# A change to a kernel

A Trainium2 kernel in raw Bass. Each change is traced through the code before it is run; then its result is given, and at the end why.

## The inputs

From the reference program:

~~~python
kernel_name = 'mk_audio_tower_d2_tok_audfeat1024_r4_02861c'
~~~

The reference program's inputs, by name, type and shape:

~~~text
x: float32 [4, 128, 750]
L0_tok_W: float32 [256, 128]
L0_tok_b: float32 [256]
L0_attn_Wq: float32 [256, 256]
L0_attn_bq: float32 [256]
L0_attn_Wk: float32 [256, 256]
L0_attn_bk: float32 [256]
L0_attn_Wv: float32 [256, 256]
L0_attn_bv: float32 [256]
L0_attn_Wo: float32 [256, 256]
L0_attn_bo: float32 [256]
L0_ffn_w_router: float32 [256, 8]
L0_ffn_fc1_w: float32 [8, 256, 512]
L0_ffn_fc2_w: float32 [8, 256, 256]
L0_ffn_gate_w: float32 [256, 512]
L0_ffn_up_w: float32 [256, 512]
L0_ffn_down_w: float32 [512, 256]
L1_attn_Wq: float32 [512, 256]
L1_attn_Wkv_down: float32 [64, 256]
L1_attn_Wk_up: float32 [512, 64]
L1_attn_Wv_up: float32 [512, 64]
L1_attn_Wo: float32 [256, 512]
L1_ffn_W_fc: float32 [1024, 256]
L1_ffn_ln_w: float32 [1024]
L1_ffn_ln_b: float32 [1024]
L1_ffn_W_proj: float32 [256, 1024]
~~~

## The kernel

This version passes the check below. Parts that the changes do not touch are left out, as marked.

~~~python
from contextlib import ExitStack
import numpy as np
import concourse.bass as bass
from concourse import mybir
F32 = mybir.dt.float32
F32R = mybir.dt.float32r
I32 = mybir.dt.int32
U32 = mybir.dt.uint32
ALU = mybir.AluOpType
ACT = mybir.ActivationFunctionType
AX = mybir.AxisListType
B, C, T, D = 4, 128, 750, 256
TT = 125
NT = T // TT
NG = B * NT
KD = D // 128
E, I, ISH = 8, 256, 512
SLOT = 128
NSLOT = (2 * B * T - E) // SLOT + E
LH, HD, LAT = 8, 64, 64
PAIRS = LH // 2
FH = 1024
FB = FH // 128
BANK = 512
HALF = T // 2
GT = 3 * TT
NGR = NG // 3
GAMMA_EPS = 1e-6
HEAD_STEPS = 2 * NT
STEPS = PAIRS * HEAD_STEPS
ALPHA = 0.1
LN_EPS = 1e-5
MASKED = -1.0e30
RSQRT_SEED = 0x5F3759DF
NEWTON = 3
LN_CHAIN = 3 + 3 * NEWTON
def build(nc, a, out, stop="F"):
    with ExitStack() as ctx:
        def sb(name, shape, dt=F32):
            return ctx.enter_context(nc.sbuf_tensor(name, shape, dt))
        def sem(name):
            return ctx.enter_context(nc.semaphore(name))
        KB = 60 * 1024
# ... lines 44 to 47 left out
        def lay(start, *tensors):
            handles = []
            for name, shape, dt in tensors:
                handles.append(nc.alloc_sbuf_tensor_at(name, [128, *shape], dt, offset=start))
                start += (4 * int(np.prod(shape)) + 31) // 32 * 32
            return handles + [start]
# ... lines 54 to 128 left out
        before = sb("before", [128, TT])
# ... lines 130 to 155 left out
        xs_dram = nc.dram_tensor("xs_dram", [NSLOT * SLOT, D], F32, kind="Internal").ap()
        ys_dram = nc.dram_tensor("ys_dram", [NSLOT * SLOT, D], F32, kind="Internal").ap()
        PS = ctx.enter_context(nc.psum_tensor("PS", [128, 8 * BANK], F32))
        def bank(i, lo=0, hi=BANK, p0=0, p1=128):
            return PS[p0:p1, i * BANK + lo:i * BANK + hi]
# ... lines 161 to 188 left out
        bias_split, bias_mm, b_out_ready, h_biased2 = sem("bias_split"), sem("bias_mm"), sem("b_out_ready"), sem("h_biased2")
        lnx_seq, fx_ready, fx_turned, x_hi_ready, x_split = (sem("lnx_seq"), sem("fx_ready"), sem("fx_turned"),
                                                             sem("x_hi_ready"), sem("x_split"))
        fc_mm, gelu_ready, lnf_seq, norm_ready = sem("fc_mm"), sem("gelu_ready"), sem("lnf_seq"), sem("norm_ready")
        n_turned, n_hi_ready, n_split, proj_mm, h_out = (sem("n_turned"), sem("n_hi_ready"), sem("n_split"),
# ... lines 194 to 201 left out
        PROJECT_AT = {HEAD_STEPS * p + i + 1: (p, i) for p in range(PAIRS) for i in range(NT)}
        QUERY_AT = {7: (1, 0), 8: (1, 1), 11: (2, 0), 12: (2, 1), 21: (3, 0), 23: (3, 1), 36: (4, 0), 43: (4, 1)}
        TURN_AT = {31: 0, 32: 2, 33: 4}
        KEYS_AT = {34: 0, 35: 1}
        VALUES_AT = 44
        STATS_AT, CHAIN_AT, NORM_AT = (10, 11, 19), range(21, 21 + LN_CHAIN // 2), (27, 28, 29)
        CUTS = ((0, HALF), (HALF, T))
        BANKS = ((0, BANK), (BANK, T))
        passed = {"dve": sem("dve_passed"), "pool": sem("pool_passed")}
        passes = {"dve": 0, "pool": 0}
        def wait_apart(eng, name, s, value, times):
            eng.wait_ge(s, value)
            eng.sem_inc(passed[name], 1)
            passes[name] += times
        def rsqrt(dve, var, y, e, t, seq, at, steps=None):
            for k in range(LN_CHAIN) if steps is None else steps:
                if k and steps is None:
                    dve.wait_ge(seq, at + k)
                if k == 0:
# ... lines 221 to 229 left out
                else:
                    op = dve.scalar_tensor_tensor(y, t, 1.5, y, ALU.subtract, ALU.mult, reverse0=True)
                op.then_inc(seq, 1)
        LN_CALL = 2 * NT + LN_CHAIN
        R_CALL = 2 * NT + 3
        LNX_CALL = 6 + LN_CHAIN
        LNF_CALL = 9 + LN_CHAIN + 1
# ... lines 237 to 250 left out
        def _(sp):
            sp.dma_start(x_in[:, :, :], a["x"].rearrange("b c t -> c b t")).then_inc(x_loaded, 16)
            sp.dma_start(w_tok[:, :], a["tok_wT"]).then_inc(wA_loaded, 16)
            sp.dma_start(b_tok[0:TT, :], a["tok_b"].partition_broadcast(TT)).then_inc(wA_loaded, 16)
            for w, n in ((wq0, "wq0"), (wk0, "wk0"), (wv0, "wv0"), (wo0, "wo0")):
                sp.dma_start(w[:, :, :], a[n]).then_inc(wA_loaded, 16)
            sp.dma_start(bq0[:, :], a["bq0"]).then_inc(wA_loaded, 16)
            sp.dma_start(bk0[:, :], a["bk0"]).then_inc(wA_loaded, 16)
            sp.dma_start(bv0[0:TT, :], a["bv0"].partition_broadcast(TT)).then_inc(wA_loaded, 16)
            sp.dma_start(bo0[0:TT, :], a["bo0"].partition_broadcast(TT)).then_inc(wA_loaded, 16)
            sp.dma_start(router[:, :, :], a["router"]).then_inc(wM_loaded, 16)
            for w, n in ((gate, "gate"), (up, "up"), (down, "down")):
                sp.dma_start(w[:, :, :], a[n]).then_inc(wM_loaded, 16)
            sp.dma_start(fc1[:, :, :, :], a["fc1"]).then_inc(wM_loaded, 16)
            sp.dma_start(fc2[:, :, :, :], a["fc2"]).then_inc(wM_loaded, 16)
            sp.dma_start(wf_raw[:, :], a["wfcT"].rearrange("p k n -> p (k n)")).then_inc(wF_loaded, 16)
            sp.dma_start(wp_raw[:, :], a["wprojT"].rearrange("p k n -> p (k n)")).then_inc(wF_loaded, 16)
            sp.dma_start(ln_w[:, :], a["ln_w"]).then_inc(wF_loaded, 16)
            sp.dma_start(ln_b[:, :], a["ln_b"]).then_inc(wF_loaded, 16)
            sp.wait_ge(consts_m, 8)
            for j in range(NSLOT):
                sp.dma_start(xs_dram[j * SLOT:(j + 1) * SLOT, :], zeros[:, :]).then_inc(zeroed, 16)
            def load(j, p):
                sp.dma_start(xg[:, p, :], xs_dram[bass.ds(j * SLOT, SLOT), :]).then_inc(xg_loaded[p], 16)
            if stop != "A":
                sp.wait_ge(scattered, 16 * 2 * NG)
                sp.wait_ge(down_mm, NG)
                if stop not in "AM":
                    for w, n in ((wq1, "wq1"), (wk_up, "wk_up"), (wo1, "wo1")):
                        sp.dma_start(w[0:HD, :, :], a[n]).then_inc(wC_loaded, 16)
                    for o in range(2):
                        sp.dma_start(wv_up[0:HD, :, o * LAT:(o + 1) * LAT], a["wv_up"]).then_inc(wC_loaded, 16)
                for j in range(2):
                    load(j, j)
                with sp.Fori(1, NSLOT // 2) as i:
                    for p in range(2):
                        sp.wait_ge(xg_turned, 2 * i + p - 1)
                        load(2 * i + p, p)
            if stop not in "AM":
                sp.wait_ge(fc2_mm, NSLOT)
                for o in range(2):
                    sp.dma_start(w_kv[:, :, o * LAT:(o + 1) * LAT], a["wkvdT"]).then_inc(wC_loaded, 16)
            if stop == "F":
                with sp.Fori(0, NGR) as g:
                    sp.wait_ge(h_out, 3 * g + 3)
                    sp.dma_start(out.rearrange("b (t p) d -> p (b t) d", p=TT)[:, bass.ds(3 * g, 3), :],
                                 h[0:TT, bass.ds(3 * g, 3), :]).then_inc(stored, 16)
                sp.wait_ge(stored, 16 * NGR)
            if stop == "C":
                sp.wait_ge(h_lat, NT * (PAIRS * B + 1))
                sp.dma_start(out.rearrange("b (t p) d -> p (b t) d", p=TT), h[0:TT, 0:NG, :]).then_inc(stored, 16)
                sp.wait_ge(stored, 16)
            if stop in "AM":
                sp.wait_ge(h_attn if stop == "A" else h_moe, NG if stop == "A" else 2 * NG)
                sp.dma_start(out.rearrange("b (t p) d -> p (b t) d", p=TT), h[0:TT, 0:NG, :]).then_inc(stored, 16)
                sp.wait_ge(stored, 16)
        WA = 10 * 16
        @block.gpsimd
        def _(pool):
# ... lines 310 to 319 left out
            pool.iota(iota_e[:, :], pattern=[[1, E]], base=0, channel_multiplier=0,
                      allow_small_or_imprecise_dtypes=True).then_inc(consts_m, 1)
            pool.iota(iota_j[:, :], pattern=[[1, NSLOT]], base=0, channel_multiplier=0,
                      allow_small_or_imprecise_dtypes=True).then_inc(consts_m, 1)
            pool.iota(iota_c[:, :], pattern=[[SLOT, NG]], base=0, channel_multiplier=0,
                      allow_small_or_imprecise_dtypes=True).then_inc(consts_m, 1)
            pool.wait_ge(consts_m, 6)
            pool.memset(restart[:, :, 0:1], 0.0).then_inc(consts_m, 1)
# ... lines 328 to 369 left out
            def pick(b, n):
                pool.wait_ge(q_mm, 2 * (PAIRS * b + n + 1))
                pool.tensor_copy(w_qp[:, :, :], w_qk[:, (n + 1) % PAIRS, :, :]).then_inc(w_picked, 1)
# ... lines 373 to 400 left out
        def _(dve):
# ... lines 402 to 419 left out
            def dve_tok(b, t, at):
                dve.wait_ge(tok_mm, NT * b + t + 1)
                dve.tensor_tensor(h[0:TT, b * NT + t, :], bank(at, 0, D, 0, TT), b_tok[0:TT, :], ALU.add)\
                    .then_inc(h_tok, 1)
# ... lines 424 to 428 left out
            with dve.Fori(0, B) as b:
# ... lines 430 to 433 left out
                def dve_scores(i):
# ... lines 435 to 439 left out
                    dve.tensor_reduce(negmax[0:TT, i % 2:i % 2 + 1], bank(s, 0, n, 0, TT), AX.X, ALU.max,
                                      negate=True).then_inc(max_ready, 1)
                def dve_pT(i):
                    dve.wait_ge(p_turned, NT * b + i + 1)
                    src = bank(4, 0, (i + 1) * 128, 0, TT).rearrange("p (k q) -> p k q", q=128)[:, :, 0:TT]
                    dve.tensor_copy(pT[0:TT, i % 2, 0:i + 1, :], src).then_inc(pT_ready, 1)
                    dve.reciprocal(rinv[0:TT, i % 4:i % 4 + 1], rowsum[0:TT, i % 2:i % 2 + 1]).then_inc(rinv_ready, 1)
                def dve_h(i):
                    dve.wait_ge(wo_mm, NT * b + i + 1)
                    dve.wait_ge(h_biased, NT * b + i + 1)
                    dve.tensor_tensor(h[0:TT, b * NT + i, :], bank(7, D, 2 * D, 0, TT), h[0:TT, b * NT + i, :],
                                      ALU.add).then_inc(h_attn, 1)
# ... lines 452 to 481 left out
            MB = ISH // 128
            def dve_act_s(c, half, m):
                dve.wait_ge(silu_s_ready, MB * c + m + 1)
                dve.tensor_tensor(act_s[:, m, half * HALF:(half + 1) * HALF], silu_s[:, m % 2, :],
                                  bank(2 * (m % 3) + 1, 0, HALF), ALU.mult).then_inc(act_s_ready, 1)
            def dve_h_shared(c, b, half):
                for t in range(3):
                    dve.wait_ge(down_mm, 3 * c + t + 1)
                    hh = h[0:TT, b * NT + half * 3 + t, :]
                    dve.tensor_tensor(hh, bank(6 + t % 2, 0, D, 0, TT), hh, ALU.add).then_inc(h_shared, 1)
# ... lines 492 to 536 left out
            def step(ins):
                steps[0] += 1
                ins.then_inc(rows_step, 1)
                dve.wait_ge(rows_step, steps[0])
# ... lines 541 to 572 left out
            def dve_expert(j, p):
                dve.wait_ge(silu_ready, j + 1)
                dve.tensor_tensor(u[:, p, :], silu[:, p, :], bank(2 + p, I, 2 * I), ALU.mult).then_inc(u_ready, 1)
            def dve_uT(j, p):
                dve.wait_ge(u_turned, j + 1)
                dve.tensor_copy(uT[:, p, :, :], bank(4 + p, 0, KD * SLOT).rearrange("p (k q) -> p k q", k=KD))\
                    .then_inc(uT_ready, 1)
# ... lines 580 to 588 left out
            for c, w in enumerate((wf_raw, wp_raw)):
                dve.tensor_reduce(absum[:, c:c + 1], w[:, :], AX.X, ALU.add, apply_absolute_value=True)\
                    .then_inc(absum_ready, 1)
            dve.wait_ge(gamma_mm, 1)
# ... lines 593 to 620 left out
            def dve_k(b, c):
                lo, hi = CUTS[c]
                dve.wait_ge(kv_hi, 3 * b + c + 1)
                dve.tensor_tensor(k_lo[:, b % 2, lo:hi], bank(7, 0, hi - lo), k_hi[:, b % 2, lo:hi].bitcast(F32),
                                  ALU.subtract).then_inc(kv_ready, 1)
            def dve_v(b):
                dve.wait_ge(kv_hi, 3 * b + 3)
                dve.tensor_tensor(v_st[0:TT, :, LAT:2 * LAT],
                                  bank(7, 0, NT * LAT, 0, TT).rearrange("p (t l) -> p t l", l=LAT),
                                  v_st[0:TT, :, 0:LAT].bitcast(F32), ALU.subtract).then_inc(kv_ready, 1)
            def dve_q(b, p, c):
                lo, hi = CUTS[c]
                dve.wait_ge(q_hi, 4 * (PAIRS * b + p) + 2 * c + 2)
                for n in range(2):
                    own, other = ((0, 64), (64, 128))[::1 - 2 * n]
                    q = q_st[:, 2 * (p % 2) + n, lo:hi]
                    dve.tensor_tensor(q[other[0]:other[1], :], bank(7, 0, hi - lo, own[0], own[1]),
                                      q[own[0]:own[1], :].bitcast(F32), ALU.subtract).then_inc(q_ready, 1)
            def dve_max(g):
                dve.wait_ge(s1_mm, first + g + 1)
                dve.tensor_reduce(negmax[0:TT, g % 2:g % 2 + 1], bank(2 * (g % 2), 0, T, 0, TT), AX.X, ALU.max,
                                  negate=True).then_inc(max1_ready, 1)
            def dve_rinv(g):
                dve.wait_ge(probs1_ready, first + g + 1)
                dve.reciprocal(rinv1[0:TT, g % 2:g % 2 + 1], rowsum[0:TT, g % 2:g % 2 + 1]).then_inc(rinv1_ready, 1)
            def dve_lo(g):
                for c in range(2):
                    dve.wait_ge(p1_hi, 2 * (first + g) + c + 1)
                    src = bank(4 + c, 0, 3 * TT, 0, TT).rearrange("p (k q) -> p k q", q=TT)
                    dve.tensor_tensor(pT1[0:TT, g % 2, 3 * c:3 * c + 3, 1, :], src,
                                      pT1[0:TT, g % 2, 3 * c:3 * c + 3, 0, :].bitcast(F32), ALU.subtract)\
                        .then_inc(p1_ready, 1)
            def dve_o(g):
                t, n = g % NT, g // NT % 2
                dve.wait_ge(pv1_mm, first + g + 1)
                dve.tensor_reduce(o_T[:, n, t * TT:(t + 1) * TT],
                                  bank(6, 0, 2 * TT).rearrange("p (a q) -> p q a", a=2), AX.X, ALU.add)\
                    .then_inc(o_ready, 1)
            def dve_out(slot, b, i, at=7):
                dve.wait_ge(out1_mm, NT * slot + i + 1)
                hh = h[0:TT, b * NT + i, :]
                dve.tensor_tensor(hh, bank(at, 0, D, 0, TT), hh, ALU.add).then_inc(h_lat, 1)
# ... lines 663 to 687 left out
            layernorm(dve, 0, LN_CALL * (2 * B + 2), 1)
            first = 0
            for c in range(2):
                dve_k(0, c)
# ... lines 692 to 702 left out
            with dve.Fori(0, B) as b:
                first = STEPS * b
                for s in range(1, STEPS + 1):
                    dve_max(s + 3)
                    dve_rinv(s + 2)
                    dve_lo(s)
                    dve_o(s - 1)
                    if s in PROJECT_AT:
                        p, i = PROJECT_AT[s]
                        dve_out(PAIRS * b + p, b if p else (b + B - 1) % B, i)
                    dve_ln(b, s)
                    if s in QUERY_AT:
                        p, c = QUERY_AT[s]
                        dve_q(b, p, c)
                    if s in KEYS_AT:
                        dve_k(b + 1, KEYS_AT[s])
                dve_v(b + 1)
            for i in range(NT):
                dve_out(PAIRS * B, B - 1, i, (7, 6)[i % 2])
            dve.wait_ge(h_lat, NT * (PAIRS * B + 1))
            if stop == "C":
                return
            dve.wait_ge(bias_split, 1)
            dve.tensor_tensor(n_lo[:, :, 0:TT], ln_b[:, :].unsqueeze(2).to_broadcast([128, FB, TT]),
                              n_hi[:, :, 0:TT].bitcast(F32), ALU.subtract).then_inc(bias_split, 1)
            dve.wait_ge(bias_mm, 1)
            dve.tensor_copy(b_out[0:TT, :], bank(7, 0, D, 0, TT)).then_inc(b_out_ready, 1)
            def rounds(g):
                return 1 if isinstance(g, int) else NGR // 2 - 1
            def dve_x(g):
                layernorm(dve, 3 * g, LNX_CALL * g, rounds(g), 3, lnx_seq, fx_ready)
            def dve_x_stats(g, f):
                at = LNX_CALL * g
                if f == 0:
                    for t in range(3):
                        dve.bn_stats(bn6[0:TT, t, :], h[0:TT, 3 * g + t, :]).then_inc(lnx_seq, 1)
                else:
                    wait_apart(dve, "dve", lnx_seq, at + 3, rounds(g))
                    for t in range(3):
                        dve.bn_aggr(mv[0:TT, t, :], bn6[0:TT, t, :]).then_inc(lnx_seq, 1)
            def dve_x_norm(g):
                dve.wait_ge(lnx_seq, LNX_CALL * (g + 1))
                for t in range(3):
                    dve.tensor_scalar(xn[0:TT, t, :], h[0:TT, 3 * g + t, :], mv[0:TT, t, 0:1], yr[0:TT, t:t + 1],
                                      ALU.subtract, ALU.mult).then_inc(fx_ready, 1)
            def dve_x_lo(g):
                for k in range(KD):
                    dve.wait_ge(x_hi_ready, KD * g + k + 1)
                    dve.tensor_tensor(x_lo[:, k, :], bank(k, 0, GT), x_hi[:, k, :].bitcast(F32), ALU.subtract)\
                        .then_inc(x_split, 1)
            def dve_bn(g, p, t):
                wait_apart(dve, "dve", gelu_ready, 3 * g + t + 1, rounds(g))
                for c in range(2):
                    dve.bn_stats(bn_f[0:TT, t, c, :], hidden[0:TT, p, t, c * BANK:(c + 1) * BANK]).then_inc(lnf_seq, 1)
            def dve_norm(g, x_too=False):
                at, x_at = LNF_CALL * g, LNX_CALL * (g + 1) + 6
                wait_apart(dve, "dve", lnf_seq, at + 6, rounds(g))
                for t in range(3):
                    dve.bn_aggr(mv_f[0:TT, t, :], bn_f[0:TT, t, :, :].rearrange("p c s -> p (c s)")).then_inc(lnf_seq, 1)
                for k in range(LN_CHAIN):
                    dve.wait_ge(lnf_seq, at + 9 + k)
                    rsqrt(dve, mv_f[0:TT, :, 1], yr_f[0:TT, :], ve_f[0:TT, :], yt_f[0:TT, :], lnf_seq, at + 9, [k])
                    if x_too:
                        dve.wait_ge(lnx_seq, x_at + k)
                        rsqrt(dve, mv[0:TT, 0:3, 1], yr[0:TT, 0:3], ve[0:TT, 0:3], yt[0:TT, 0:3], lnx_seq, x_at, [k])
                dve.wait_ge(lnf_seq, at + 9 + LN_CHAIN)
                dve.scalar_tensor_tensor(nm_f[0:TT, :], mv_f[0:TT, :, 0], -1.0, yr_f[0:TT, :], ALU.mult, ALU.mult)\
                    .then_inc(lnf_seq, 1)
            def dve_n_lo(g, f):
                dve.wait_ge(n_hi_ready, FB * g + f + 1)
                dve.scalar_tensor_tensor(n_lo[:, f, :], bank(f % 2, 0, GT), ln_w[:, f:f + 1],
                                         n_hi[:, f, :].bitcast(F32), ALU.mult, ALU.subtract).then_inc(n_split, 1)
            def dve_out(g, t):
                dve.wait_ge(proj_mm, 3 * g + t + 1)
                dve.wait_ge(h_biased2, 3 * g + t + 1)
                hh = h[0:TT, 3 * g + t, :]
                dve.tensor_tensor(hh, bank(6 + t % 2, 0, D, 0, TT), hh, ALU.add).then_inc(h_out, 1)
            def dve_step(g, p, more=True, more2=True):
                if more:
                    dve_x_lo(g + 1)
                for f in range(FB):
                    dve_n_lo(g, f)
                    if more2 and f < 2:
                        dve_x_stats(g + 2, f)
                    if more and f in (2, 4, 6):
                        dve_bn(g + 1, 1 - p, (f - 2) // 2)
                if more:
                    dve_norm(g + 1, more2)
                if more2:
                    dve_x_norm(g + 2)
                for t in range(3):
                    dve_out(g, t)
            dve_x(0)
            dve_x_lo(0)
            dve_x(1)
            for t in range(3):
                dve_bn(0, 0, t)
            dve_norm(0)
            with dve.Fori(0, NGR // 2 - 1) as i:
                for p in range(2):
                    dve_step(2 * i + p, p)
            dve_step(NGR - 2, 0, True, False)
            dve_step(NGR - 1, 1, False, False)
            dve.wait_ge(passed["dve"], passes["dve"])
        @block.scalar
        def _(act):
            act.wait_ge(const_made, 2)
            act.wait_ge(wA_loaded, WA)
            with act.Fori(0, B) as b:
                for t in range(NT):
                    act.wait_ge(xn_turned, NT * b + t + 1)
                    act.copy(xT[:, :, t * TT:(t + 1) * TT],
                             bank(t, 0, KD * TT).rearrange("p (k q) -> p k q", k=KD)).then_inc(xT_ready, 1)
                for j in range(8):
                    m, half, isk = j // 2 % 2, j % 2, j // 4
                    dst = (kT if isk else qT)[:, m, half * 375:(half + 1) * 375]
                    act.wait_ge(qk_mm, 8 * b + j + 1)
                    act.activation(dst, bank(j, 0, 375), ACT.Identity,
                                   bias=(bk0 if isk else bq0s)[:, m:m + 1], scale=1.0 if isk else 1.0 / 16)\
                        .then_inc(qk_ready, 1)
                def act_exp(i):
                    n, s = (i + 1) * TT, i % 2
                    act.wait_ge(max_ready, NT * b + i + 1)
                    act.activation(probs[0:TT, s, 0:n], bank(2 * s, 0, n, 0, TT), ACT.Exp,
                                   bias=negmax[0:TT, s:s + 1], scale=1.0, accum_out=rowsum[0:TT, s:s + 1])\
                        .then_inc(probs_ready, 1)
                def act_ctx(i):
                    act.wait_ge(pv_mm, NT * b + i + 1)
                    act.wait_ge(rinv_ready, NT * b + i + 1)
                    act.mul(ctxt[0:TT, :], bank(6, 0, D, 0, TT), rinv[0:TT, i % 4:i % 4 + 1]).then_inc(ctx_ready, 1)
                def act_ctxT(i):
                    act.wait_ge(ctx_turned, NT * b + i + 1)
                    act.copy(ctxT[:, :, :], bank(7, 0, KD * TT).rearrange("p (k q) -> p k q", k=KD))\
                        .then_inc(ctxT_ready, 1)
                act_exp(0)
                for i in range(NT + 2):
                    if i + 1 < NT:
                        act_exp(i + 1)
                    if i >= 2:
                        act_ctxT(i - 2)
                    if 1 <= i <= NT:
                        act_ctx(i - 1)
            if stop == "A":
                return
            MB = ISH // 128
            def act_silu_s(c, m):
                act.wait_ge(gu_mm, MB * c + m + 1)
                if m >= 2:
                    act.wait_ge(act_s_ready, MB * c + m - 1)
                act.activation(silu_s[:, m % 2, :], bank(2 * (m % 3), 0, HALF), ACT.Silu).then_inc(silu_s_ready, 1)
            with act.Fori(0, B) as b:
                for t in range(NT):
                    act.wait_ge(xn_turned, NT * b + NG + t + 1)
                    act.copy(xT[:, :, t * TT:(t + 1) * TT],
                             bank(t, 0, KD * TT).rearrange("p (k q) -> p k q", k=KD)).then_inc(xT_ready, 1)
                act_silu_s(b, 0)
                act.wait_ge(xT_ready, NT * b + NG + NT)
                act.copy(xT_late[:, :, bass.ds(b * HALF, HALF)], xT[:, :, HALF:T]).then_inc(x_late, 1)
                for m in range(1, MB):
                    act_silu_s(b, m)
                act.wait_ge(x_late, b + 1)
            act.wait_ge(gap_ready, B)
            act.activation(gap[0:TT, 1, :], gap[0:TT, 0, :], ACT.Exp).then_inc(share_exp, 1)
            with act.Fori(B, 2 * B) as c:
                for m in range(MB):
                    act_silu_s(c, m)
            def act_xgT(j, p):
                act.wait_ge(xg_turned, j + 1)
                act.copy(xgT[:, p, :, :], bank(p, 0, KD * SLOT).rearrange("p (k q) -> p k q", k=KD))\
                    .then_inc(xgT_ready, 1)
            def act_silu(j, p):
                act.wait_ge(fc1_mm, j + 1)
                act.activation(silu[:, p, :], bank(2 + p, 0, I), ACT.Silu).then_inc(silu_ready, 1)
            def act_y(j, p, wait):
                act.wait_ge(fc2_mm, j + 1)
                if wait:
                    act.wait_ge(y_stored[p], 8 * (j - p))
                act.copy(y_out[:, p, :], bank(6 + p, 0, D)).then_inc(y_ready, 1)
            def store_y(j, p):
                act.wait_ge(y_ready, j + 1)
                act.dma_start(ys_dram[bass.ds(j * SLOT, SLOT), :], y_out[:, p, :]).then_inc(y_stored[p], 16)
# ... lines 884 to 887 left out
            act_xgT(2, 0)
            act_y(0, 0, False)
            act_silu(2, 0)
            store_y(0, 0)
            act_xgT(3, 1)
            act_y(1, 1, False)
            act_silu(3, 1)
            store_y(1, 1)
            with act.Fori(2, NSLOT // 2) as i:
                for p in range(2):
                    act_xgT(2 * i + p, p)
                    act_y(2 * i + p - 2, p, True)
                    act_silu(2 * i + p, p)
                    store_y(2 * i + p - 2, p)
            for p in range(2):
                act_y(NSLOT - 2 + p, p, True)
                store_y(NSLOT - 2 + p, p)
            if stop == "M":
# ... lines 906 to 913 left out
            def act_xT1(b, t):
                act.wait_ge(xn_turned, NT * b + 2 * NG + t + 2)
                act.copy(xT[:, :, t * TT:(t + 2) * TT],
                         bank(7, 0, KD * 2 * TT).rearrange("p (k q) -> p k q", k=KD)).then_inc(xT_ready, 2)
            def act_k(b, c):
                lo, hi = CUTS[c]
                act.wait_ge(kv_mm, 3 * b + c + 1)
                act.copy(k_hi[:, b % 2, lo:hi], bank(7, 0, hi - lo)).then_inc(kv_hi, 1)
            def act_v(b):
                act.wait_ge(kv_mm, 3 * b + 3)
                act.copy(v_st[0:TT, :, 0:LAT], bank(7, 0, NT * LAT, 0, TT).rearrange("p (t l) -> p t l", l=LAT))\
                    .then_inc(kv_hi, 1)
            def act_q(b, p, c):
                lo, hi = CUTS[c]
                act.wait_ge(q_mm, 2 * (PAIRS * b + p) + c + 1)
                for n, (p0, p1) in enumerate(((0, 64), (64, 128))):
                    act.copy(q_st[p0:p1, 2 * (p % 2) + n, lo:hi], bank(7, 0, hi - lo, p0, p1)).then_inc(q_hi, 1)
            def act_exp1(g):
                act.wait_ge(max1_ready, first + g + 1)
                act.activation(probs1[0:TT, g % 3, :], bank(2 * (g % 2), 0, T, 0, TT), ACT.Exp,
                               bias=negmax[0:TT, g % 2:g % 2 + 1], scale=1.0,
                               accum_out=rowsum[0:TT, g % 2:g % 2 + 1]).then_inc(probs1_ready, 1)
            def act_scale(g):
                act.wait_ge(rinv1_ready, first + g + 1)
                act.mul(probs1[0:TT, g % 3, :], probs1[0:TT, g % 3, :], rinv1[0:TT, g % 2:g % 2 + 1])\
                    .then_inc(scaled_ready, 1)
            def act_hi(g):
                for c in range(2):
                    act.wait_ge(p1_turned, 2 * (first + g) + c + 1)
                    src = bank(4 + c, 0, 3 * TT, 0, TT).rearrange("p (k q) -> p k q", q=TT)
                    act.copy(pT1[0:TT, g % 2, 3 * c:3 * c + 3, 0, :], src).then_inc(p1_hi, 1)
            for t in range(0, NT, 2):
                act_xT1(0, t)
            first = 0
            for c in range(2):
                act_k(0, c)
            for c in range(2):
                act_q(0, 0, c)
            act_v(0)
            act_exp1(0)
            act_exp1(1)
            act_scale(0)
            act_exp1(2)
            act_scale(1)
            act_hi(0)
            with act.Fori(0, B) as b:
                first = STEPS * b
                for s in range(1, STEPS + 1):
                    act_exp1(s + 2)
                    act_scale(s + 1)
                    act_hi(s)
                    if s in QUERY_AT:
                        p, c = QUERY_AT[s]
                        act_q(b, p, c)
                    if s in TURN_AT:
                        act_xT1(b + 1, TURN_AT[s])
                    if s in KEYS_AT:
                        act_k(b + 1, KEYS_AT[s])
                act.wait_ge(pv1_mm, STEPS * (b + 1))
                act_v(b + 1)
            if stop == "C":
                return
            act.wait_ge(h_lat, NT * (PAIRS * B + 1))
            act.wait_ge(w_picked, PAIRS * B + 1)
            act.copy(n_hi[:, :, 0:TT], ln_b[:, :].unsqueeze(2).to_broadcast([128, FB, TT])).then_inc(bias_split, 1)
            def act_x_hi(g):
                for k in range(KD):
                    act.wait_ge(fx_turned, KD * g + k + 1)
                    act.copy(x_hi[:, k, :], bank(k, 0, GT)).then_inc(x_hi_ready, 1)
            def act_gelu(g, p, t):
                s = 2 + 2 * ((3 * p + t) % 2)
                act.wait_ge(fc_mm, 3 * g + t + 1)
                act.activation(hidden[0:TT, p, t, :], bank(s, 0, FH, 0, TT), ACT.Gelu).then_inc(gelu_ready, 1)
            def act_norm(g, p):
                act.wait_ge(lnf_seq, LNF_CALL * (g + 1))
                for t in range(3):
                    act.activation(hidden[0:TT, p, t, :], hidden[0:TT, p, t, :], ACT.Identity,
                                   bias=nm_f[0:TT, t:t + 1], scale=yr_f[0:TT, t:t + 1]).then_inc(norm_ready, 1)
            def act_n_hi(g, f):
                act.wait_ge(n_turned, FB * g + f + 1)
                act.mul(n_hi[:, f, :], bank(f % 2, 0, GT), ln_w[:, f:f + 1]).then_inc(n_hi_ready, 1)
            def act_step(g, p, more=True):
                if more:
                    act_x_hi(g + 1)
                for f in range(FB):
                    act_n_hi(g, f)
                    if more and f in (2, 4, 6):
                        act_gelu(g + 1, 1 - p, (f - 2) // 2)
                if more:
                    act_norm(g + 1, 1 - p)
            act_x_hi(0)
            for t in range(3):
                act_gelu(0, 0, t)
            act_norm(0, 0)
            with act.Fori(0, NGR // 2 - 1) as i:
                for p in range(2):
                    act_step(2 * i + p, p)
            act_step(NGR - 2, 0)
            act_step(NGR - 1, 1, False)
        @block.tensor
        def _(pe):
            pe.wait_ge(wA_loaded, WA)
            pe.wait_ge(ident_made, 4)
            def embed(t, at):
                pe.matmul(bank(at, 0, D, 0, TT), ewma[:, t * TT:(t + 1) * TT], w_tok[:, :],
                          start=True, stop=True).then_inc(tok_mm, 1)
            pe.wait_ge(ew_step, 6)
            for t in range(NT):
                embed(t, t)
            with pe.Fori(0, B) as b:
                for t in range(NT):
                    pe.wait_ge(xn_ready, NT * b + t + 1)
                    for k in range(KD):
                        mm = pe.transpose(bank(t, k * TT, (k + 1) * TT), xn[0:TT, t, k * 128:(k + 1) * 128], ident[0:TT, 0:TT])
                    mm.then_inc(xn_turned, 1)
                pe.wait_ge(xT_ready, NT * b + NT)
                for j in range(8):
                    m, half, w = j // 2 % 2, j % 2, (wk0 if j // 4 else wq0)
                    for k in range(KD):
                        mm = pe.matmul(bank(j, 0, 375), w[:, k, m * 128:(m + 1) * 128],
                                       xT[:, k, half * 375:(half + 1) * 375], start=k == 0, stop=k == KD - 1)
                    mm.then_inc(qk_mm, 1)
                for t in range(NT):
                    pe.wait_ge(qk_ready, 8 * b + t + 1)
                    for k in range(KD):
                        mm = pe.matmul(bank(t, 0, D, 0, TT), xT[:, k, t * TT:(t + 1) * TT], wv0[:, k, :],
                                       start=k == 0, stop=k == KD - 1)
                    mm.then_inc(v_mm, 1)
                pe.wait_ge(qk_ready, 8 * b + 8)
                pe.wait_ge(v_ready, NT * b + NT)
                def scores(i):
                    n, s = (i + 1) * TT, 2 * (i % 2)
                    if i >= 2:
                        pe.wait_ge(probs_ready, NT * b + i - 1)
                    for lo in range(0, n, BANK):
                        hi = min(n, lo + BANK)
                        for k in range(KD):
                            mm = pe.matmul(bank(s, lo, hi, 0, TT), qT[:, k, i * TT:(i + 1) * TT], kT[:, k, lo:hi],
                                           start=k == 0, stop=k == KD - 1)
                    mm.then_inc(s_mm, 1)
                def turn_probs(i):
                    pe.wait_ge(probs_ready, NT * b + i + 1)
                    if i >= 1:
                        pe.wait_ge(pT_ready, NT * b + i)
                    for k in range(i + 1):
                        mm = pe.transpose(bank(4, k * 128, k * 128 + TT, 0, TT),
                                          probs[0:TT, i % 2, k * TT:(k + 1) * TT], ident[0:TT, 0:TT])
                    mm.then_inc(p_turned, 1)
                def weigh_values(i):
                    pe.wait_ge(pT_ready, NT * b + i + 1)
                    for k in range(i + 1):
                        mm = pe.matmul(bank(6, 0, D, 0, TT), pT[0:TT, i % 2, k, :], v0[0:TT, k, :],
                                       start=k == 0, stop=k == i)
                    mm.then_inc(pv_mm, 1)
                def turn_ctx(i):
                    pe.wait_ge(ctx_ready, NT * b + i + 1)
                    if i >= 1:
                        pe.wait_ge(h_attn, NT * b + i)
                    for k in range(KD):
                        mm = pe.transpose(bank(7, k * TT, (k + 1) * TT), ctxt[0:TT, k * 128:(k + 1) * 128],
                                          ident[0:TT, 0:TT])
                    mm.then_inc(ctx_turned, 1)
                def project(i):
                    pe.wait_ge(ctxT_ready, NT * b + i + 1)
                    for k in range(KD):
                        mm = pe.matmul(bank(7, D, 2 * D, 0, TT), ctxT[:, k, :], wo0[:, k, :],
                                       start=k == 0, stop=k == KD - 1)
                    mm.then_inc(wo_mm, 1)
                scores(0)
                scores(1)
                for i in range(NT + 2):
                    if i < NT:
                        turn_probs(i)
                    if i + 2 < NT:
# ... lines 1088 to 1103 left out
            MB = ISH // 128
# ... lines 1105 to 1144 left out
            flat = hots[0:TT, :, :].rearrange("p t e -> p (t e)")
            pe.matmul(bank(6, 0, NG * E, 0, TT), before[0:TT, :], flat, start=True, stop=True)
            pe.matmul(bank(7, 0, NG * E, 0, TT), ones[0:TT, 0:TT], flat, start=True, stop=True).then_inc(rank_mm, 1)
            pe.wait_ge(rows_ready, 1)
            pe.wait_ge(x_late, B)
# ... lines 1150 to 1152 left out
            def turn_x(j, p):
                pe.wait_ge(xg_loaded[p], 8 * (j - p) + 16)
                for k in range(KD):
                    mm = pe.transpose(bank(p, k * SLOT, (k + 1) * SLOT), xg[:, p, k * 128:(k + 1) * 128], ident[:, :])
                mm.then_inc(xg_turned, 1)
            def turn_u(j, p):
                pe.wait_ge(u_ready, j + 1)
                for k in range(KD):
                    mm = pe.transpose(bank(4 + p, k * SLOT, (k + 1) * SLOT), u[:, p, k * 128:(k + 1) * 128], ident[:, :])
                mm.then_inc(u_turned, 1)
            def first(j, p, e):
                pe.wait_ge(xgT_ready, j + 1)
                for k in range(KD):
                    mm = pe.matmul(bank(2 + p, 0, 2 * I), xgT[:, p, k, :], fc1[:, e, k, :],
                                   start=k == 0, stop=k == KD - 1)
                mm.then_inc(fc1_mm, 1)
            def second(j, p, e, wait=True):
                pe.wait_ge(uT_ready, j + 1)
                if wait:
# ... lines 1172 to 1176 left out
            def expert_of(j):
                return pe.value_load(slot_e[0:1, bass.ds(j, 1)], min_val=0, max_val=E - 1)
            pe.wait_ge(rows_ready, 2)
            turn_x(0, 0)
            first(0, 0, expert_of(0))
            turn_x(1, 1)
            turn_u(0, 0)
            first(1, 1, expert_of(1))
            turn_x(2, 0)
            second(0, 0, expert_of(0), False)
            turn_u(1, 1)
            first(2, 0, expert_of(2))
            turn_x(3, 1)
            second(1, 1, expert_of(1), False)
            turn_u(2, 0)
            first(3, 1, expert_of(3))
            with pe.Fori(2, NSLOT // 2) as i:
                for p in range(2):
# ... lines 1195 to 1198 left out
                    turn_u(j - 1, 1 - p)
                    first(j, p, e_first)
            second(NSLOT - 2, 0, expert_of(NSLOT - 2))
            turn_u(NSLOT - 1, 1)
            second(NSLOT - 1, 1, expert_of(NSLOT - 1))
            pe.wait_ge(absum_ready, 2)
            pe.wait_ge(y_ready, NSLOT)
            pe.matmul(bank(7, 0, 2), ones[:, :], absum[:, :], start=True, stop=True).then_inc(gamma_mm, 1)
            pe.wait_ge(tern_step, 1)
            if stop == "M":
# ... lines 1209 to 1211 left out
            for n in range(LH):
                for k in range(KD):
                    col = (n // 2 * KD + k) * 128 + n % 2 * LAT
                    pe.matmul(bank(0, col, col + LAT), wq1[0:HD, n, k * 128:(k + 1) * 128], wk_up[0:HD, n, :],
                              start=True, stop=True)
                mm = pe.matmul(bank(2 + n // 2, n % 2 * D, (n % 2 + 1) * D), wv_up[0:HD, n, :], wo1[0:HD, n, :],
                               start=True, stop=True)
            mm.then_inc(w_mm, 1)
            pe.wait_ge(w_folded, 6)
            def turn_x1(b, t):
                pe.wait_ge(xn_ready, NT * b + 2 * NG + 2 * NT + t + 2)
                for k in range(KD):
                    for i in range(2):
                        mm = pe.transpose(bank(7, (2 * k + i) * TT, (2 * k + i + 1) * TT),
                                          xn[0:TT, t + i, k * 128:(k + 1) * 128], ident[0:TT, 0:TT])
                mm.then_inc(xn_turned, 2)
            def keys(b, c):
                lo, hi = CUTS[c]
                for k in range(KD):
                    mm = pe.matmul(bank(7, 0, hi - lo), w_kv[:, k, :], xT[:, k, lo:hi], start=k == 0, stop=k == KD - 1)
                mm.then_inc(kv_mm, 1)
            def values():
                for t in range(NT):
                    for k in range(KD):
                        mm = pe.matmul(bank(7, t * LAT, (t + 1) * LAT, 0, TT), xT[:, k, t * TT:(t + 1) * TT],
                                       w_kv[:, k, 0:LAT], start=k == 0, stop=k == KD - 1)
                mm.then_inc(kv_mm, 1)
            def queries(b, p, c):
                lo, hi = CUTS[c]
                if c == 0:
                    pe.wait_ge(w_picked, PAIRS * b + p + 1)
                for k in range(KD):
                    mm = pe.matmul(bank(7, 0, hi - lo), w_qp[:, k, :], xT[:, k, lo:hi], start=k == 0, stop=k == KD - 1)
                mm.then_inc(q_mm, 1)
            def scores1(g, kv):
                p, n, t = g // HEAD_STEPS, g // NT % 2, g % NT
                q = q_st[:, 2 * (p % 2) + n, t * TT:(t + 1) * TT]
                if g >= 2:
                    pe.wait_ge(probs1_ready, first + g - 1)
                for kh in (k_hi, k_lo):
                    for lo, hi in BANKS:
# ... lines 1253 to 1255 left out
            def turn_probs1(g):
                pe.wait_ge(scaled_ready, first + g + 1)
                for c in range(2):
                    if g:
                        pe.wait_ge(p1_ready, 2 * (first + g) - 1 + c)
                    for k in range(3):
                        mm = pe.transpose(bank(4 + c, k * TT, (k + 1) * TT, 0, TT),
# ... lines 1263 to 1265 left out
            def weigh1(g):
                pe.wait_ge(p1_ready, 2 * (first + g) + 2)
                pe.wait_ge(o_ready, first + g + 1)
                for k in range(NT):
                    mm = pe.matmul(bank(6, 0, 2 * TT), v_st[0:TT, k, :],
# ... lines 1271 to 1273 left out
            def project1(p, i, at=7):
                for n in range(2):
                    mm = pe.matmul(bank(at, 0, D, 0, TT), o_T[:, n, i * TT:(i + 1) * TT],
                                   w_vo[:, 2 * p + n, :], start=n == 0, stop=n == 1)
                mm.then_inc(out1_mm, 1)
# ... lines 1279 to 1308 left out
            values()
            first = 0
            for g in range(3):
                scores1(g, 0)
            turn_probs1(0)
            scores1(3, 0)
            with pe.Fori(0, B) as b:
                first = STEPS * b
                for s in range(1, STEPS + 1):
                    if s + 3 in range(HEAD_STEPS, STEPS + 1, HEAD_STEPS):
                        pe.wait_ge(q_ready, 4 * (PAIRS * b + (s + 3) // HEAD_STEPS + 1))
                    if s + 3 == STEPS:
                        pe.wait_ge(kv_ready, 3 * (b + 1) + 2)
                    scores1(s + 3, b if s + 3 < STEPS else b + 1)
                    turn_probs1(s)
                    if s in PROJECT_AT:
                        p, i = PROJECT_AT[s]
                        bank7_free(b, s)
                        project1((p - 1) % PAIRS, i)
                    if s in QUERY_AT:
                        bank7_free(b, s)
                        queries(b, *QUERY_AT[s])
                    if s in TURN_AT:
                        bank7_free(b, s)
                        turn_x1(b + 1, TURN_AT[s])
                    if s in KEYS_AT:
                        bank7_free(b, s)
                        pe.wait_ge(xT_ready, NT * (b + 1) + 2 * NG + NT)
                        keys(b + 1, KEYS_AT[s])
                    if s == VALUES_AT:
                        bank7_free(b, s)
                        values()
                    if s == 1:
                        pe.wait_ge(kv_ready, 3 * b + 3)
                    weigh1(s - 1)
            pe.wait_ge(kv_ready, 3 * B + 3)
            pe.wait_ge(o_ready, STEPS * B + 1)
            for i in range(NT):
                if i >= 2:
                    pe.wait_ge(h_lat, NT * PAIRS * B + i - 1)
                project1(PAIRS - 1, i, (7, 6)[i % 2])
            pe.wait_ge(h_lat, NT * (PAIRS * B + 1))
            pe.wait_ge(max1_ready, STEPS * B + 4)
            pe.wait_ge(p1_ready, 2 * (STEPS * B + 1))
            pe.wait_ge(scaled_ready, STEPS * B + 2)
            pe.wait_ge(rinv1_ready, STEPS * B + 3)
            pe.wait_ge(q_ready, 4 * (PAIRS * B + 1))
            if stop == "C":
                return
            pe.wait_ge(bias_split, 2)
            for f in range(FB):
                for half, nt in enumerate((n_hi, n_lo)):
                    mm = pe.matmul(bank(7, 0, D, 0, TT), nt[:, f, 0:TT], w_p[:, f, :],
                                   start=f == 0 and half == 0, stop=f == FB - 1 and half == 1)
            mm.then_inc(bias_mm, 1)
            def turn_x3(g):
                pe.wait_ge(fx_ready, 3 * g + 3)
                for k in range(KD):
                    for t in range(3):
                        mm = pe.transpose(bank(k, t * TT, (t + 1) * TT), xn[0:TT, t, k * 128:(k + 1) * 128],
                                          ident[0:TT, 0:TT])
                    mm.then_inc(fx_turned, 1)
            def fc(g, p, t, half, wait=True):
                s = 2 + 2 * ((3 * p + t) % 2) + half
                if half == 0:
                    pe.wait_ge(x_split, KD * g + KD)
                    if wait:
                        pe.wait_ge(gelu_ready, 3 * g + t - 1)
                for k in range(KD):
                    for part, xt in enumerate((x_hi, x_lo)):
                        mm = pe.matmul(bank(s, 0, BANK, 0, TT), xt[:, k, t * TT:(t + 1) * TT],
                                       w_f[:, k, half * BANK:(half + 1) * BANK],
                                       start=k == 0 and part == 0, stop=k == KD - 1 and part == 1)
                if half:
                    mm.then_inc(fc_mm, 1)
            def turn_n(g, p, f):
                if f == 0:
                    pe.wait_ge(norm_ready, 3 * g + 3)
                if f >= 2:
                    pe.wait_ge(n_split, FB * g + f - 1)
                for t in range(3):
                    mm = pe.transpose(bank(f % 2, t * TT, (t + 1) * TT), hidden[0:TT, p, t, f * 128:(f + 1) * 128],
                                      ident[0:TT, 0:TT])
                mm.then_inc(n_turned, 1)
            def proj(g, t, first=False):
                pe.wait_ge(n_split, FB * g + FB)
                if not first or t == 2:
                    pe.wait_ge(h_out, 3 * g + t - 1)
                for f in range(FB):
                    for half, nt in enumerate((n_hi, n_lo)):
                        mm = pe.matmul(bank(6 + t % 2, 0, D, 0, TT), nt[:, f, t * TT:(t + 1) * TT], w_p[:, f, :],
                                       start=f == 0 and half == 0, stop=f == FB - 1 and half == 1)
                mm.then_inc(proj_mm, 1)
            def step3(g, p, more=True, first=False):
                if more:
                    turn_x3(g + 1)
                    pe.wait_ge(x_split, KD * g + 2 * KD)
                for f in range(FB):
                    turn_n(g, p, f)
                    if more and f in (1, 3, 5):
                        fc(g + 1, 1 - p, f // 2, 0)
                    if more and f in (2, 4, 6):
                        fc(g + 1, 1 - p, f // 2 - 1, 1)
                for t in range(3):
                    proj(g, t, first)
            turn_x3(0)
            pe.wait_ge(b_out_ready, 1)
            for t in range(3):
                for half in range(2):
                    fc(0, 0, t, half, t == 2)
            step3(0, 0, True, True)
            step3(1, 1)
            with pe.Fori(1, NGR // 2 - 1) as i:
                for p in range(2):
                    step3(2 * i + p, p)
            step3(NGR - 2, 0)
            step3(NGR - 1, 1, False)
def layout(x, L0_tok_W, L0_tok_b, L0_attn_Wq, L0_attn_bq, L0_attn_Wk, L0_attn_bk, L0_attn_Wv, L0_attn_bv, L0_attn_Wo,
           L0_attn_bo, L0_ffn_w_router, L0_ffn_fc1_w, L0_ffn_fc2_w, L0_ffn_gate_w, L0_ffn_up_w, L0_ffn_down_w,
           L1_attn_Wq, L1_attn_Wkv_down, L1_attn_Wk_up, L1_attn_Wv_up, L1_attn_Wo, L1_ffn_W_fc, L1_ffn_ln_w,
           L1_ffn_ln_b, L1_ffn_W_proj):
    kp = lambda w: np.moveaxis(np.asarray(w).reshape(*w.shape[:-2], -1, 128, w.shape[-1]), -2, 0)
    cols = lambda v: np.asarray(v).reshape(-1, 128).T
    heads = lambda w: np.asarray(w).reshape(LH, HD, -1).transpose(1, 0, 2)
    arrays = dict(
        x=x, tok_wT=np.asarray(L0_tok_W).T, tok_b=L0_tok_b, wq0=kp(L0_attn_Wq), wk0=kp(L0_attn_Wk), wv0=kp(L0_attn_Wv),
        wo0=kp(L0_attn_Wo), bq0=cols(L0_attn_bq), bk0=cols(L0_attn_bk), bv0=L0_attn_bv, bo0=L0_attn_bo,
        router=kp(L0_ffn_w_router), fc1=kp(L0_ffn_fc1_w), fc2=kp(L0_ffn_fc2_w), gate=kp(L0_ffn_gate_w), up=kp(L0_ffn_up_w),
        down=kp(L0_ffn_down_w), wq1=heads(L1_attn_Wq), wkvdT=kp(np.asarray(L1_attn_Wkv_down).T), wk_up=heads(L1_attn_Wk_up),
        wv_up=heads(L1_attn_Wv_up), wo1=heads(np.asarray(L1_attn_Wo).T), wfcT=kp(np.asarray(L1_ffn_W_fc).T),
        ln_w=cols(L1_ffn_ln_w), ln_b=cols(L1_ffn_ln_b), wprojT=kp(np.asarray(L1_ffn_W_proj).T))
    return {n: np.ascontiguousarray(v) for n, v in arrays.items()}
def kernel(**inputs):
    import concourse.bacc as bacc
    from concourse.bass_utils import run_bass_kernel_spmd
    nc = bacc.Bacc("TRN2", target_bir_lowering=False, num_devices=1)
    arrays = layout(**inputs)
    a = {n: nc.dram_tensor(f"in_{n}", v.shape, mybir.dt.from_np(v.dtype), kind="ExternalInput").ap()
         for n, v in arrays.items()}
    out = nc.dram_tensor("out", (B, T, D), F32, kind="ExternalOutput").ap()
    build(nc, a, out)
    r = run_bass_kernel_spmd(nc, [{f"in_{n}": v for n, v in arrays.items()}], core_ids=[0])
    return r.results[0]["out"]
~~~

## The check

Each version is built for the chip and then run in the instruction-level simulator with its race detector on. The run must end, and the outputs must be finite and agree with the reference within bounds. A version can fail by a data race, a semaphore race, a deadlock, NaN or inf, wrong values, a read of memory that it has not written, or a refusal by the build. The simulator fills memory that was never written with NaN and refuses most reads of bytes that still belong to an earlier tile.

## Change 1, to the kernel above

~~~diff
--- before.py
+++ after.py
@@ -778,26 +778,28 @@
                 hh = h[0:TT, 3 * g + t, :]
                 dve.tensor_tensor(hh, bank(6 + t % 2, 0, D, 0, TT), hh, ALU.add).then_inc(h_out, 1)
             def dve_step(g, p, more=True, more2=True):
-                if more:
-                    dve_x_lo(g + 1)
                 for f in range(FB):
                     dve_n_lo(g, f)
                     if more2 and f < 2:
                         dve_x_stats(g + 2, f)
-                    if more and f in (2, 4, 6):
-                        dve_bn(g + 1, 1 - p, (f - 2) // 2)
+                    if more and f in (2, 4, 7):
+                        dve_bn(g + 1, 1 - p, f // 2 - 1)
                 if more:
                     dve_norm(g + 1, more2)
                 if more2:
                     dve_x_norm(g + 2)
-                for t in range(3):
-                    dve_out(g, t)
+                dve_out(g, 0)
+                dve_out(g, 1)
+                if more2:
+                    dve_x_lo(g + 2)
+                dve_out(g, 2)
             dve_x(0)
             dve_x_lo(0)
             dve_x(1)
             for t in range(3):
                 dve_bn(0, 0, t)
             dve_norm(0)
+            dve_x_lo(1)
             with dve.Fori(0, NGR // 2 - 1) as i:
                 for p in range(2):
                     dve_step(2 * i + p, p)
@@ -992,24 +994,25 @@
             def act_n_hi(g, f):
                 act.wait_ge(n_turned, FB * g + f + 1)
                 act.mul(n_hi[:, f, :], bank(f % 2, 0, GT), ln_w[:, f:f + 1]).then_inc(n_hi_ready, 1)
-            def act_step(g, p, more=True):
-                if more:
-                    act_x_hi(g + 1)
+            def act_step(g, p, more=True, more2=True):
                 for f in range(FB):
                     act_n_hi(g, f)
-                    if more and f in (2, 4, 6):
-                        act_gelu(g + 1, 1 - p, (f - 2) // 2)
+                    if more and f in (2, 4, 7):
+                        act_gelu(g + 1, 1 - p, f // 2 - 1)
                 if more:
                     act_norm(g + 1, 1 - p)
+                if more2:
+                    act_x_hi(g + 2)
             act_x_hi(0)
             for t in range(3):
                 act_gelu(0, 0, t)
             act_norm(0, 0)
+            act_x_hi(1)
             with act.Fori(0, NGR // 2 - 1) as i:
                 for p in range(2):
                     act_step(2 * i + p, p)
-            act_step(NGR - 2, 0)
-            act_step(NGR - 1, 1, False)
+            act_step(NGR - 2, 0, True, False)
+            act_step(NGR - 1, 1, False, False)
         @block.tensor
         def _(pe):
             pe.wait_ge(wA_loaded, WA)
@@ -1399,9 +1402,8 @@
                         mm = pe.matmul(bank(6 + t % 2, 0, D, 0, TT), nt[:, f, t * TT:(t + 1) * TT], w_p[:, f, :],
                                        start=f == 0 and half == 0, stop=f == FB - 1 and half == 1)
                 mm.then_inc(proj_mm, 1)
-            def step3(g, p, more=True, first=False):
+            def step3(g, p, more=True, more2=True, first=False):
                 if more:
-                    turn_x3(g + 1)
                     pe.wait_ge(x_split, KD * g + 2 * KD)
                 for f in range(FB):
                     turn_n(g, p, f)
@@ -1409,20 +1411,24 @@
                         fc(g + 1, 1 - p, f // 2, 0)
                     if more and f in (2, 4, 6):
                         fc(g + 1, 1 - p, f // 2 - 1, 1)
-                for t in range(3):
-                    proj(g, t, first)
+                proj(g, 0, first)
+                proj(g, 1, first)
+                if more2:
+                    turn_x3(g + 2)
+                proj(g, 2, first)
             turn_x3(0)
             pe.wait_ge(b_out_ready, 1)
             for t in range(3):
                 for half in range(2):
                     fc(0, 0, t, half, t == 2)
-            step3(0, 0, True, True)
+            turn_x3(1)
+            step3(0, 0, first=True)
             step3(1, 1)
             with pe.Fori(1, NGR // 2 - 1) as i:
                 for p in range(2):
                     step3(2 * i + p, p)
-            step3(NGR - 2, 0)
-            step3(NGR - 1, 1, False)
+            step3(NGR - 2, 0, True, False)
+            step3(NGR - 1, 1, False, False)
 def layout(x, L0_tok_W, L0_tok_b, L0_attn_Wq, L0_attn_bq, L0_attn_Wk, L0_attn_bk, L0_attn_Wv, L0_attn_bv, L0_attn_Wo,
            L0_attn_bo, L0_ffn_w_router, L0_ffn_fc1_w, L0_ffn_fc2_w, L0_ffn_gate_w, L0_ffn_up_w, L0_ffn_down_w,
            L1_attn_Wq, L1_attn_Wkv_down, L1_attn_Wk_up, L1_attn_Wv_up, L1_attn_Wo, L1_ffn_W_fc, L1_ffn_ln_w,
~~~

### Trace

1. Hunks, in order.
- `dve_step`: `dve_x_lo(g + 1)` leaves the top. `dve_x_lo(g + 2)` appears between `dve_out(g, 1)` and `dve_out(g, 2)`. The third `dve_bn` moves from f=6 to f=7. Touches banks 0/1, `x_lo`, `x_split`, `bn_f`, `lnf_seq`.
- DVE prologue: `dve_x_lo(1)` is added after `dve_norm(0)`.
- `act_step`: `act_x_hi(g + 2)` at the end replaces `act_x_hi(g + 1)` at the top; the third gelu moves to f=7; the prologue gains `act_x_hi(1)`; the tail calls pass `more2=False`.
- `step3`: `turn_x3(g + 2)` sits between `proj(g, 1)` and `proj(g, 2)`. The signature gains `more2`. The prologue gains `turn_x3(1)`, and the tail calls change.

2. Constants and counts. NG = 24, NGR = 8, KD = 2, FB = 8.
- DVE and ACT loop i = 0..2, so g = 0..5, then steps 6 and 7. PE runs steps 0 and 1 by hand, loops i = 1..2 (g = 2..5), then 6 and 7.
- `turn_x3`: 0 and 1 in the prologue, 2..7 from steps 0..5. `act_x_hi` and `dve_x_lo` cover the same eight groups in the same order.
- Step 6 has `more2` False on all three engines, so no group 8 is asked for. `x_split` ends at 16, and PE step 6 waits 2*6+4 = 16.
- `step3(0, 0, first=True)` names `first`, so the inserted parameter does not capture it. `step3(NGR - 1, 1, False, False)` maps to more and more2.

3. Index change: `f // 2 - 1` for f = 2, 4, 7 gives 0, 1, 2. All three tiles are still processed once and in order, on both engines. The `wait_apart` calls keep their number and their `rounds(g)`, so the final wait on `passed["dve"]` still matches.

4. Prologue liveness.
- PE: `turn_x3(0)`, six `fc` halves for group 0 (t=2 waits `gelu_ready` 1), then `turn_x3(1)`, which waits `fx_ready` 6.
- DVE gives 6 in `dve_x(1)`, before any `dve_bn`.
- ACT: x_hi(0), three gelus, `act_norm(0, 0)` on `lnf_seq`, then `act_x_hi(1)` on `fx_turned` 3 and 4. DVE reaches `dve_x_lo(1)` after `dve_norm(0)` and waits `x_hi_ready` 3 and 4.
- PE step 0 waits `x_split` 4. No cycle.

5. Does `turn_x3(1)` overwrite banks 0/1 too early? `fc(0, 0, 0, 0)` waited `x_split` 2, and `x_split` comes after DVE's read, which itself followed ACT's. Closed.

6. Step 0, late gelu. Could PE block on gelu 2, which now follows `act_n_hi(0, 7)`?
- `fc(1, 1, 2, 0)` after `turn_n` 5 waits `gelu_ready` 3+2-1 = 4, the t=0 gelu, issued at f=2. It shares banks 2+2*(5%2) = 4/5 with t=0 (3%2 = 1), so that wait is the right one.
- `turn_n(0, 0, 7)` waits `n_split` 6, which needs only `dve_n_lo(0, 5)`. On DVE the bn at f=4 waits `gelu_ready` 5, whose `fc_mm` 5 comes after `turn_n` 4; that needs `n_split` 3, already issued.
- The next group's `fc(2, 0, 0, 0)` waits `gelu_ready` 5 for banks 2/3, last read by gelu (1, t=1), which is count 5. Gelu 6 guards banks 4/5 through `fc(2, 0, 1, 0)`, which waits 6. Closed.

7. End of step 0, possible deadlock. PE issues proj(0,0), proj(0,1), then waits `fx_ready` 9.
- DVE needs `gelu_ready` 6 for the last bn, whose matmuls are already issued, then `dve_norm(1, True)` and `dve_x_norm(2)` reach 9 with nothing further from PE.
- DVE does `dve_out(0, 0)` on `proj_mm` 1 and `dve_out(0, 1)` on 2, then x_lo(2) on `x_hi_ready` 5 and 6.
- ACT has finished `act_norm(1, 1)` and takes `fx_turned` 5 and 6, both before proj(0,2).
- proj(0,2) waits `h_out` 1, supplied before the x_lo. DVE then takes `proj_mm` 3.
- In a middle step g=3, proj(3,0) waits `h_out` 8, proj(3,1) waits 9, proj(3,2) waits 10; all are supplied before `dve_x_lo(5)`.

8. Banks 0/1 at the new place: could `turn_x3(g + 2)` hit a bank still being read? proj(g,0) waited `n_split` 8g+8, so `dve_n_lo(g, 7)` is done, and each `dve_n_lo` waited `n_hi_ready`, so ACT's reads are done too. In the other direction, `turn_n(g+1, ·, 0)` follows the wait `x_split` 2(g+1)+4 = 2(g+3), the completion of x_lo(g+2). Both directions are closed.

9. `x_hi` and `x_lo` are single buffers, now refilled before the next step. Who may still read them? Group g+1's `fc` matmuls all stand before proj(g,0) on PE. The Trainium skill page on TensorE states that MATMULs start and complete in program order, so `fx_turned` for g+2 implies those reads ended. `act.wait_ge(fx_turned, KD * g + k + 1)` guards x_hi, and `x_hi_ready` carries that to x_lo. DVE's earlier read of x_hi in x_lo(g+1) is covered by `x_split`, then PE.

10. `xn`, `mv`, `yr`: the removed top block used to order `dve_x_norm(g + 2)` after `turn_x3(g + 1)`. Does that protection survive? x_lo(g+1) now runs in step g-1 (or in the prologue for group 1), still after x_norm(g+1) and before step g's statistics. Its wait on `x_hi_ready` 2(g+1)+2 implies `fx_turned` for both halves, which implies `fx_ready` and the end of the xn reads. So the xn rewrite, the new `bn_aggr` into `mv` and the `yr` chain all remain ordered.

11. `n_hi`/`n_lo` against proj(g,2): ACT no longer waits for a transpose at the top of step g+1. `act_n_hi(g+1, f)` waits `n_turned` 8(g+1)+f+1, from a transpose issued after proj(g,2). DVE follows through `n_hi_ready`. Closed.

12. Banks 6/7: proj(g+1,0) writes bank 6, last read by `dve_out(g, 2)`, but waits only `h_out` 3g+2. Is that read ordered? proj also waits `n_split` 8(g+1)+8, produced by DVE instructions queued after `dve_out(g, 2)`. The PSUM page calls VectorE's queue strict FIFO, and each `n_lo` also waits on ACT and on the transpose. This chain stands as in the kernel before, since `dve_out(g, 2)` is still last in its step.

13. `hidden`, `bn_f`, `yr_f`: gelu for g+1 writes slot 1-p, whose transposes for g-1 ended before this step's `fc_mm`. `dve_norm` waits `lnf_seq` at+6 after the sixth `bn_stats`. `act_norm` waits the full `LNF_CALL`. Unharmed by the shift to f=7.

14. Semaphores: `fx_turned`, `x_hi_ready`, `x_split`, `gelu_ready` and `h_out` each keep one incrementing engine and rising thresholds. The Pool code producing `h_biased2` is left out, as are the bodies of `layernorm` and part of `rsqrt`; the diff does not alter them, and the order in which DVE raises `fx_ready` is unchanged.

15. Weighing. No new operand, shape or engine appears, and no space grows. The riskiest new access is the early rewrite of `x_hi`/`x_lo`, closed by the `fx_turned` wait behind group g+1's `fc` matmuls; next is the reuse of banks 0/1, closed by `pe.wait_ge(n_split, FB * g + FB)`. The forecast is a pass.

Verdict before the run: it passes the check (chance of passing: 93 in 100).

### Result

The version passed the check.

## Why change 1 passed

A near version deadlocked:

~~~text
DeadlockException: Deadlock detected!
simulate(): machine quiescent with 56 timeline(s) still parked — deadlock:
  core 0 I-3846: parked on SemWait { wait: SyncWait { sync_type: semaphore, id: 189, ant_name: Some("n_hi_ready"), wait_mode: sem_ge_imm, wait_value: Some(57), wait_reg: None }, receive_overhead_ns: 7 }
  core 0 I-5278: parked on SemWait { wait: SyncWait { sync_type: semaphore, id: 188, ant_name: Some("n_turned"), wait_mode: sem_ge_imm, wait_value: Some(57), wait_reg: None }, receive_overhead_ns: 8 }
[cut]
~~~

From that version to this one:

~~~diff
--- before.py
+++ after.py
@@ -1388,5 +1388,4 @@
                 if f == 0:
                     pe.wait_ge(norm_ready, 3 * g + 3)
-                    pe.wait_ge(x_split, KD * g + 2 * KD)
                 if f >= 2:
                     pe.wait_ge(n_split, FB * g + f - 1)
@@ -1405,4 +1404,6 @@
                 mm.then_inc(proj_mm, 1)
             def step3(g, p, more=True, more2=True, first=False):
+                if more:
+                    pe.wait_ge(x_split, KD * g + 2 * KD)
                 for f in range(FB):
                     turn_n(g, p, f)
~~~

The easiest place to break is the PE wait in `step3` that keeps `turn_n(g, p, 0)` off banks 0/1 until x_lo(g+1) has read them: `pe.wait_ge(x_split, KD * g + 2 * KD)`. The change removes `turn_x3(g + 1)` from beside it but keeps the wait under `if more:`. Eight groups with KD = 2 raise `x_split` to 16 at most. Step 6 asks for 12 + 4 = 16 and is met; step 7 has `more` False and asks for nothing.

The near version put the same wait inside `turn_n` under `if f == 0:`, without that condition. In its last step, g = 7, it asks for 14 + 4 = 18, which no instruction produces. The message names `n_turned` with value 57 = 8*7 + 1, the first transpose of group 7, and `n_hi_ready` with value 57, the DVE's wait one link down. The PE wait on `x_split` is not in the visible part of the message, but it is the line that differs and precedes that transpose.

The deciding rule comes from the code: a threshold must be reachable by the total of its increments. For the other steps the moved wait is the same one, so the order on banks 0/1 is unchanged. The early refill of `x_hi` is covered by `fx_turned`, because the TensorE page says MATMULs complete in program order.

On a chip. No chip run of this version is shown, and a pass in the simulator leaves that open.

The trace in hindsight. The forecast was right. Step 2 decided it: it counted `x_split` to 16, matched step 6's wait of 16 and noted that step 7 passes `more` False. Steps 7 to 10 closed the moved transposes, bank reuse and single buffers. The recount agrees on `fx_ready` 9, `h_out` 8, 9, 10 for g = 3, and `gelu_ready` 4, 5, 6. Step 14 left the bodies of `layernorm`, part of `rsqrt` and the Pool code for `h_biased2` unread, as not printed; the pass settles these in the simulator only. Step 12 leans on the VectorE queue's FIFO order, which the PSUM page states.

To carry over. When a software pipeline is deepened by a stage, compute each moved wait's threshold for the last step and compare it with the semaphore's final total; a wait on the next group's work needs the same `more` condition as that work.
